# A change to a kernel

A Trainium2 kernel in raw Bass. Each change is traced through the code before it is run; then its result is given, and at the end why.

## The inputs

From the reference program:

~~~python
kernel_name = 'mk_prb_d1_jaxref_r4_9d34b8'
_drawn_inputs = setup_inputs
def setup_inputs(seed: int=0):
    np.random.seed(seed)
    _w = jnp.asarray
    def _L0_attn_setup():
        import jax, jax.numpy as jnp
        import numpy as np
        B, L, C, H, W = (4, 1024, 256, 16, 128)
        D = C // H
        STRIDE = W // 2
        def _local_attention(x, w_qkv, b_qkv, w_out, b_out):
            b, l, c = x.shape
            pad = -l % W
            x = jnp.pad(x, ((0, 0), (0, pad), (0, 0)))
            lp = l + pad
            qkv = (x @ w_qkv + b_qkv).reshape(b, lp, 3, H, D).transpose(2, 0, 3, 1, 4)
            q, k, v = (qkv[0], qkv[1], qkv[2])
            nw = (lp - W) // STRIDE + 1
            idx = jnp.arange(nw)[:, None] * STRIDE + jnp.arange(W)[None, :]
            qw = q[:, :, idx, :]
            kw = k[:, :, idx, :]
            vw = v[:, :, idx, :]
            scores = jnp.einsum('bhnqd,bhnkd->bhnqk', qw, kw) / jnp.sqrt(jnp.float32(D))
            probs = jax.nn.softmax(scores, axis=-1)
            ow = jnp.einsum('bhnqk,bhnkd->bhnqd', probs, vw)
            o = ow.transpose(0, 2, 3, 1, 4).reshape(b, nw * W, c)
            o = o @ w_out + b_out
            return o[:, :l, :]
        key = jax.random.key(seed)
        k0, k1, k2 = jax.random.split(key, 3)
        s = 0.02
        return {'x': jax.random.normal(k0, (B, L, C), jnp.float32), 'w_qkv': jax.random.normal(k1, (C, 3 * C), jnp.float32) * s, 'b_qkv': jnp.zeros((3 * C,), jnp.float32), 'w_out': jax.random.normal(k2, (C, C), jnp.float32) * s, 'b_out': jnp.zeros((C,), jnp.float32)}
    _L0_attn_in = _L0_attn_setup()
    def _L0_ffn_setup():
        import jax, jax.numpy as jnp
        import numpy as np
        TOP_K = 2
        key = jax.random.key(seed)
        k1, k2, k3, k4 = jax.random.split(key, 4)
        B, T, D, H, E = (2, 512, 256, 512, 8)
        x = jax.random.normal(k1, (B, T, D), dtype=jnp.float32)
        w12 = jax.random.normal(k2, (E, 2 * H, D), dtype=jnp.float32) * D ** (-0.5)
        w3 = jax.random.normal(k3, (E, D, H), dtype=jnp.float32) * H ** (-0.5)
        gate_w = jax.random.normal(k4, (E, D), dtype=jnp.float32) * D ** (-0.5)
        return {'x': x, 'w12': w12, 'w3': w3, 'gate_w': gate_w}
    _L0_ffn_in = _L0_ffn_setup()
    _d = {'L0_attn_x': _L0_attn_in['x'], 'L0_attn_w_qkv': _L0_attn_in['w_qkv'], 'L0_attn_b_qkv': _L0_attn_in['b_qkv'], 'L0_attn_w_out': _L0_attn_in['w_out'], 'L0_attn_b_out': _L0_attn_in['b_out'], 'L0_ffn_w12': _L0_ffn_in['w12'], 'L0_ffn_w3': _L0_ffn_in['w3'], 'L0_ffn_gate_w': _L0_ffn_in['gate_w']}
    _x0 = _d['L0_attn_x']
    _d['L0_attn_x'] = jax.random.normal(jax.random.fold_in(jax.random.key(seed), 1), (8, 512, 256), dtype=_x0.dtype)
    del _x0
    return _d
def setup_inputs(seed=0):
    import zlib
    import numpy as np
    out = dict(_drawn_inputs(seed))
    spreads = {'L0_attn_b_qkv': (0.0, 0.285), 'L0_attn_b_out': (0.0, 0.1)}
    factors = {'L0_attn_w_qkv': 7.014}
    for name, (base, spread) in spreads.items():
        noise = np.random.default_rng([zlib.crc32(name.encode()), seed]).standard_normal(out[name].shape)
        drawn = base * np.exp(spread * noise) if base else spread * noise
        out[name] = jnp.asarray(drawn.astype(out[name].dtype))
    for name, factor in factors.items():
        out[name] = (out[name] * factor).astype(out[name].dtype)
    return out
~~~

## The kernel

This version passes the check below. Parts that the changes do not touch are left out, as marked.

~~~python
# ... lines 1 to 4 stand in the diff
F32 = mybir.dt.float32
BF16 = mybir.dt.bfloat16
F32R = mybir.dt.float32r
I32 = mybir.dt.int32
U32 = mybir.dt.uint32
# ... lines 10 to 15 stand in the diff
TB = L // P
NT = B * TB
H, HD = 16, 16
WIN, STRIDE = 128, 64
NWIN = L // WIN
SPAN = STRIDE * (NWIN - 1) + WIN
HH = H // 2
UNITS = 2 * NWIN
HQ = HH // 2
# ... lines 25 to 27 left out
SLOT_TILES = (2 * B * L + E * (P - 1)) // P
XS_TILES = SLOT_TILES + 1
KT = 2 * NT
DUMP_ROW = 2 * B * L
EARLY = 4
LATE = 6
PLACES_POOL = 48
LAST = B - 1
EXTRA = 2
WE = NC_D * 2 * FH + FC * D
EPS = 1e-5
BANK = 512
FAR = -3.0e38
ROUND = 1.5 * 2.0 ** 23
Q_LEVELS = (0, 0, 1, 0, 2, 1)
K_LEVELS = (0, 1, 0, 2, 0, 1)
NLEV = len(Q_LEVELS)
STK = NLEV * HD
BLOCKS = (0, 2, 1, 3)
# ... lines 47 to 72 stand in the diff
def layer(nc, x, wqkv, bqk, bv, wout, bout, gate, wexp, out):
    with ExitStack() as ctx:
        def sb(name, shape, dt=F32):
            return ctx.enter_context(nc.sbuf_tensor(name, shape, dt))
# ... lines 77 to 79 left out
        def sem(name):
            return ctx.enter_context(nc.semaphore(name))
        xn_dram = nc.dram_tensor("xn_scratch", (B * L, D), F32, kind="Internal").ap()
        ys_dram = nc.dram_tensor("ys_scratch", (DUMP_ROW + SLOT_TILES * P, D), F32, kind="Internal").ap()
        pd_dram = nc.dram_tensor("parts_scratch", (B, NPART, 2, H, HD, SPAN), BF16, kind="Internal").ap()
        xt_dram = nc.dram_tensor("xt_scratch", (B, P, NC_D, SPAN), F32, kind="Internal").ap()
        rows_dram = nc.dram_tensor("rows_scratch", (EXTRA * L, D), F32, kind="Internal").ap()
# ... lines 87 to 114 stand in the diff
        REST = WORK[:, at:at + SPAN]
        at += SPAN
        XNT = WORK[:, at:at + NC_D * SPAN].rearrange("p (c t) -> p c t", c=NC_D)
        at += NC_D * SPAN
        PT = WORK[:, at:at + 4 * BANK].rearrange("p (r n) -> p r n", r=4)
        assert at + 4 * BANK <= 4928
        at = 0
        def work(n):
            nonlocal at
            at += n
            assert at <= 4928
            return WORK[:, at - n:at]
# ... lines 127 to 136 stand in the diff
            at += n
            assert at <= E * WE
            v = WALL[:, at - n:at]
            return v if dt == F32 else v.bitcast(dt)
        at = EARLY * WE
# ... lines 142 to 155 left out
        at = LATE * WE
# ... lines 157 to 163 left out
        EJF = temp(XS_TILES)
        CF = temp(E + NINT)
# ... lines 166 to 168 left out
        LANE = CF[:, n:n + P]
        KTI = CF[:, n + P:n + P + KT]
        LANE_OWN = CF[:, n + P + KT:n + P + KT + 1]
        DUMP = CF[:, n + P + KT + 1:n + P + KT + 1 + XS_TILES]
        SLOTF = temp(KT).rearrange("p (k t) -> p k t", k=2)
        TILE, IN_TILE, TMPS = (temp(KT) for _ in range(3))
# ... lines 175 to 186 stand in the diff
        YG = WALL[:, 0:2 * NT * D].rearrange("p (t k d) -> p t k d", k=2, d=D)
        XR = WALL[:, 2 * NT * D:].rearrange("p (t d) -> p t d", d=D)
        PS = ctx.enter_context(nc.psum_tensor("PS", [P, 8 * BANK], F32))
        def bank(k, n=1):
# ... lines 191 to 196 stand in the diff
        FIRST_STEP = NT // 4
        BV_BANK = bank(1)[:, NT * E:NT * E + D]
# ... lines 199 to 203 left out
        consts_in = sem("consts_in")
        consts_made = sem("consts_made")
# ... lines 206 to 210 left out
        values_taken = sem("values_taken")
        temps_done = sem("temps_done")
        xt_out = sem("xt_out")
        xnt_in = sem("xnt_in")
# ... lines 215 to 225 left out
        t_full, t_free = sem("t_full"), sem("t_free")
        w_full, w_free = sem("w_full"), sem("w_free")
        s_full, s_free = sem("s_full"), sem("s_free")
# ... lines 229 to 234 stand in the diff
        parts_out = sem("parts_out")
        stack_in = [[sem(f"stack_in{par}_{half}") for half in range(2)] for par in range(2)]
# ... lines 237 to 239 left out
        y_stored = sem("y_stored")
# ... lines 241 to 250 left out
        rest_in = [sem("rest_in0"), sem("rest_in1")]
        extra_in = [sem("extra_in0"), sem("extra_in1")]
        extra_ready = sem("extra_ready")
        pool_step = sem("pool_step")
# ... lines 255 to 266 stand in the diff
        def low_part(eng, j, k, half):
            weights = weights_of(eng, j, half)
            eng.wait_ge(high_ready[half], j + 1)
            eng.tensor_tensor(out=WS[:, 1 - k, half, 1], in0=weights, in1=WS[:, 1 - k, half, 0].bitcast(F32),
                              op=ALU.subtract).then_inc(low_ready[half], 1)
        @block.sync
        def _(sp):
            xv = x.rearrange("(t p) d -> p t d", p=P)
            for g in range(4):
                sp.dma_start(XN[:, 8 * g:8 * g + 8, :], xv[:, 8 * g:8 * g + 8, :]).then_inc(x_in[g], 16)
            nv = xn_dram.rearrange("(t p) d -> p t d", p=P)
            for g in range(4):
                sp.wait_ge(xn_ready, 8 * g + 8)
# ... lines 280 to 286 stand in the diff
                        sp.wait_ge(parts_ready, nb * 4 + (2 * half + i + 1))
                        for l in range(NPART):
                            sp.dma_start(of(l, blk // 2, half), PARTS[:, l, blk, :]).then_inc(parts_out, 16)
                def back(half):
                    sp.wait_ge(parts_out, nb * PARTS_OUT + (2 if at_once else half + 1) * (PARTS_OUT // 2))
                    for k, stack, levels in ((0, QS, Q_LEVELS), (1, KS, K_LEVELS)):
                        for l in range(NLEV):
                            sp.dma_start(stack[HD * l:HD * l + HD, par, half * HH:(half + 1) * HH],
                                         of(levels[l], k, half).rearrange("(h d) t -> d h t", d=HD)
                                         ).then_inc(stack_in[par][half], 16)
                out_(0)
                if at_once:
                    out_(1)
                back(0)
                if not at_once:
                    out_(1)
                back(1)
            stacks(0, 0, at_once=True)
# ... lines 305 to 339 stand in the diff
            send(LAST)
            sp.wait_ge(out_done, 16 * B)
        @block.gpsimd
        def _(pool):
            made = 0
            def one(ins):
                nonlocal made
                made += 1
                ins.then_inc(consts_made, 1)
                pool.wait_ge(consts_made, made)
# ... lines 350 to 354 left out
            for part in range(2):
                one(pool.affine_select(out=SEL[:], in_=SEL[:], compare_op=ALU.not_equal, fill=1.0, base=-HH * part,
                                       pattern=[[-1, HH], [0, P]], channel_multiplier=1))
            one(pool.memset(ONES, 1.0))
# ... lines 359 to 365 stand in the diff
            one(pool.iota(INTS[:, 0:E], [[-1, E]], base=E, channel_multiplier=0))
# ... lines 367 to 380 left out
            step = Count()
            def link(ins):
                ins.then_inc(pool_step, 1)
                pool.wait_ge(pool_step, step.add())
# ... lines 385 to 427 left out
                pool.wait_ge(y_out[k], 16 * ((SLOT_TILES + 1 - k) // 2))
# ... lines 429 to 438 stand in the diff
            act.sem_inc(probs_ready, 2)
# ... lines 440 to 443 left out
            def take_part(blk, bk, full, n):
                if blk == 0:
                    wait_some(act, parts_out, c["NB"].now() * PARTS_OUT)
# ... lines 447 to 457 left out
            for i in range(NT // 2):
# ... lines 459 to 465 left out
                at = xt_at(2 * i)
# ... lines 467 to 470 left out
                if i == FIRST_STEP:
                    act.wait_ge(consts_in, 80)
                    for n, blk in enumerate(BLOCKS):
                        take_part(blk, FIRST_BANK[blk], first_full, n + 1)
                if i % 2 == 0 and i:
                    src = i // 2 - 1
                    act.wait_ge(tok_free, i)
                    if src:
                        act.dma_start(xt_dram[src], XT[:, :, xt_at(src * TB):xt_at(src * TB) + SPAN]).then_inc(xt_out, 16)
            act.wait_ge(tok_free, NT // 2)
# ... lines 481 to 499 stand in the diff
            def rows_back(b):
# ... lines 501 to 519 stand in the diff
                        act.wait_ge(early_done, 1)
                        act.wait_ge(xt_out, 16 * (B - 1))
                        for e in range(EARLY, LATE):
                            load_expert(e)
                    if first == 1 and u == 4:
# ... lines 525 to 534 stand in the diff
            for stage in range(2):
                if stage == 0:
# ... lines 537 to 553 stand in the diff
                    if used is not None:
# ... lines 555 to 562 left out
                act.wait_ge(probs_ready, c["ST"].now() + 2)
# ... lines 564 to 600 left out
                act.wait_ge(high_ready[1], XS_TILES)
                act.sem_inc(phase_done, 1)
# ... lines 603 to 610 stand in the diff
            def tt(o, a, b, op):
                return dve.tensor_tensor(out=o, in0=a, in1=b, op=op)
            def ts(o, a, s1, s2, op0, op1):
                return dve.tensor_scalar(out=o, in0=a, scalar1=s1, scalar2=s2, op0=op0, op1=op1)
            def red(o, a, op, **kw):
                return dve.tensor_reduce(out=o, in_=a, axis=AX_X, op=op, **kw)
# ... lines 617 to 623 left out
            def variance(g):
                lo, hi = 8 * g, 8 * g + 8
# ... lines 626 to 644 left out
            def normalise(g):
                lo, hi = 8 * g, 8 * g + 8
# ... lines 647 to 652 left out
                link(tt(rs, rs, tmp, ALU.mult))
# ... lines 654 to 659 stand in the diff
                    variance(g + 1)
                normalise(g)
            dve.wait_ge(consts_made, CONSTS)
            link(dve.tensor_copy(REV, CF[:, 0:E]))
            dve.wait_ge(consts_in, 80)
            for k in range(NC_D):
                dve.tensor_copy(BVB[:, k, :], BV[:, k:k + 1].to_broadcast([P, P])).then_inc(bv_ready, 1)
            def split(n, first=False):
                blk = BLOCKS[n]
                wait_some(dve, parts_ready, c["QK"].now())
                dve.wait_ge(part0_ready, c["QK"].add())
                dve.wait_ge(*((first_full, n + 1) if first else (w_full, c["W"].add())))
                bk = FIRST_BANK[blk] if first else W_BANK
                rest = dve.scalar_tensor_tensor(out=REST, in0=bk[:, 0:SPAN], scalar=BQK[:, blk:blk + 1],
# ... lines 674 to 676 left out
                else:
                    rest.then_inc(w_free, 1)
                    dve.wait_ge(w_free, c["W"].now() + 1)
                link(dve.tensor_copy(PARTS[:, 1, blk, :], REST))
# ... lines 681 to 688 stand in the diff
                    link(red(most, scores, ALU.max))
# ... lines 690 to 699 left out
                tt(MASK[:, ts_, :], oh1, oh2, ALU.add).then_inc(mask_ready, 1)
                tt(PA[:, ts_], M2[:, ts_], M1[:, ts_], ALU.subtract).then_inc(gap_ready, 1)
            for n in range(4):
                split(n, True)
# ... lines 704 to 711 stand in the diff
            dve.wait_ge(ranks_full, 1)
# ... lines 713 to 725 left out
            link(tt(EXC, INC, TOT, ALU.subtract))
# ... lines 727 to 739 stand in the diff
            link(tt(CMP, inc[:, :, NT - 1:NT].to_broadcast([P, E, NT]), TH.unsqueeze(1).to_broadcast([P, E, NT]),
# ... lines 741 to 745 left out
            dve.sem_inc(bases_ready, 1)
# ... lines 747 to 761 stand in the diff
                total = row(t, XR)
# ... lines 763 to 766 left out
            def project(rest, b, n):
                if rest is not None:
                    total = row(b * TB + n, XR)
                    link(tt(total, total, BOUT[:], ALU.add))
                    weigh(b * TB + n)
                    dve.wait_ge(r_full, c["R"].add())
                    tt(row(b * TB + n), R_BANK[:, 0:D], total, ALU.add).then_inc(r_free, 1)
                else:
                    dve.wait_ge(r_full, c["R"].add())
                    tt(row(b * TB + n), R_BANK[:, 0:D], BOUT[:], ALU.add).then_inc(r_free, 1)
# ... lines 777 to 782 left out
            def tags(q):
# ... lines 784 to 787 left out
                tt(TAG[:, s, 0, :], hit, wide(KTI[:, s], XS_TILES), ALU.mult).then_inc(tags_made, 1)
                ts(TAG[:, s, 1, :], hit, LANE_OWN, None, ALU.mult, ALU.bypass).then_inc(tags_made, 1)
# ... lines 790 to 796 stand in the diff
                link(dve.tensor_copy(MAP.rearrange("p v j -> p (v j)"), MAP_BANK))
                dve.sem_inc(map_taken, 1)
                hi, lo = MAP[:, 0, :], MAP[:, 1, :]
                link(dve.scalar_tensor_tensor(out=MA, in0=hi, scalar=float(P), in1=lo, op0=ALU.mult, op1=ALU.add))
                link(ts(MB, hi, 0.0, float(P), ALU.is_gt, ALU.mult))
# ... lines 802 to 817 stand in the diff
                    if not last:
                        if u < 4:
# ... lines 820 to 826 stand in the diff
                    if not (last and u >= UNITS - 2):
                        take_max()
                    if first == 0 and u >= 3:
                        if u == 3:
                            dve.wait_ge(tiles_ready, 2)
                        tags(u - 3)
                    if first == 1 and u < 2:
                        tags(5 + u)
# ... lines 835 to 865 stand in the diff
                def hidden(j, k):
                    dve.wait_ge(tanh_ready, j + 1)
                    dve.scalar_tensor_tensor(out=HID[:, k, :], in0=HID[:, k, :], scalar=1.0, in1=bank(2 * k),
                                             op0=ALU.add, op1=ALU.mult).then_inc(g_done, 1)
                    dve.wait_ge(g_done, j + 3)
                    dve.wait_ge(h2_full, j + 1)
                    tt(HID[:, k, :], HID[:, k, :], bank(2 * k + 1), ALU.mult).then_inc(hid_done, 1)
# ... lines 873 to 889 left out
                dve.wait_ge(low_ready[1], XS_TILES)
                dve.sem_inc(phase_done, 1)
# ... lines 892 to 898 stand in the diff
                for ch in range(NC_D):
# ... lines 900 to 906 left out
            pe.wait_ge(consts_made, 2)
# ... lines 908 to 950 left out
            mm(bank(0)[:, NT * E:2 * NT * E], ONES, MASK.rearrange("p t e -> p (t e)")).then_inc(ranks_full, 1)
            def scores(par, u):
                n, half = u // 2, u % 2
                wait_some(pe, s_free, c["S"].now())
# ... lines 955 to 959 left out
                c["S"].add()
# ... lines 961 to 967 stand in the diff
                w = slice(n * STRIDE, n * STRIDE + WIN)
                pe.wait_ge(t_free, c["T"].now())
                for q in range(2):
                    pe.wait_ge(probs_ready, c["ST"].now() + 1)
# ... lines 972 to 978 left out
            def weighted(u, behind):
                n, half = u // 2, u % 2
                if half == 0:
# ... lines 982 to 1003 stand in the diff
                last.then_inc(r_full, 1)
                c["R"].add()
# ... lines 1006 to 1017 stand in the diff
                for q in range(8):
                    pe.wait_ge(tags_made, 2 * q + 2)
                    for s in range(q * PIECE, (q + 1) * PIECE):
# ... lines 1021 to 1030 stand in the diff
                        if u < 4:
                            queries_keys(BLOCKS[u])
                        else:
                            values(u - 4)
                    if u in (1, UNITS - 1):
                        weighted(u - 1, 2)
                    if not (last and u == UNITS - 1):
                        shift_row()
                    if 1 < u < UNITS - 1:
                        weighted(u - 1, 2)
# ... lines 1041 to 1049 stand in the diff
                    if first == 1 and u == 2:
# ... lines 1051 to 1075 stand in the diff
                pe.wait_ge(t_free, c["T"].now())
                pe.wait_ge(w_free, c["W"].now() + 1)
                pe.wait_ge(s_free, c["S"].now())
                pe.wait_ge(probs_ready, c["ST"].now() + 2)
# ... lines 1080 to 1106 left out
                def down(j, at):
                    pe.wait_ge(ht_free, j + 2)
                    pe.wait_ge(ys_ready, j + 1)
                    for f in range(FC):
                        last = mm(bank(7)[:, 0:D], HTS[:, f, :],
                                  WALL[:, bass.ds(at + 2 * NC_D * FH + f * D, D)], f == 0, f == FC - 1)
                    last.then_inc(y_full, 1)
# ... lines 1114 to 1120 left out
                with pe.Fori(0, SLOT_TILES // 2) as i:
                    for k in range(2):
                        j = 2 * i + k
                        up(j + 1, 1 - k, 0)
                        at = expert(j)
# ... lines 1126 to 1137 left out
def kernel(**inputs):
    import numpy as np
    import concourse.bacc as bacc
    from concourse.bass_utils import run_bass_kernel_spmd
# ... lines 1142 to 1155 stand in the diff
    }
    arrays = {f"in_{k}": np.ascontiguousarray(v) for k, v in arrays.items()}
# ... lines 1158 to 1164 left out
~~~

## The check

Each version is built for the chip and then run in the instruction-level simulator with its race detector on. The run must end, and the outputs must be finite and agree with the reference within bounds. A version can fail by a data race, a semaphore race, a deadlock, NaN or inf, wrong values, a read of memory that it has not written, or a refusal by the build. The simulator fills memory that was never written with NaN and refuses most reads of bytes that still belong to an earlier tile.

## Change 1, to the kernel above

~~~diff
--- before.py
+++ after.py
@@ -1,4 +1,4 @@
-from contextlib import ExitStack, contextmanager
+from contextlib import ExitStack
 from functools import partial
 import concourse.bass as bass
 from concourse import mybir
@@ -10,6 +10,7 @@
 ALU = mybir.AluOpType
 ACT = mybir.ActivationFunctionType
 AX_X = mybir.AxisListType.X
+AX_XY = mybir.AxisListType.XY
 P = 128
 B, L, D = 8, 512, 256
 NC_D = D // P
@@ -47,26 +48,17 @@
 CHUNKS = 4
 NPART = 3
 PARTS_OUT = 4 * NPART * 16
-MID_PAIRS = (B - 4) // 2
+GROUP = 32
+PLACES_A = 36
+SWAP = [(i + HD) % GROUP for i in range(GROUP)]
 class Count:
-    def __init__(self, start=0, per=0):
-        self.base, self.n, self.per = start, 0, per
+    def __init__(self, start=0):
+        self.n = start
     def add(self, k=1):
         self.n += k
-        return self.base + self.n
+        return self.n
     def now(self, less=0):
-        return self.base + (self.n - less)
-@contextmanager
-def loop(eng, times, *counts):
-    starts = [c.now() for c in counts]
-    with eng.Fori(0, times) as i:
-        for c, s in zip(counts, starts):
-            c.base, c.n = i * c.per + s, 0
-        yield i
-        for c in counts:
-            assert c.n == c.per, (c.n, c.per)
-    for c, s in zip(counts, starts):
-        c.base, c.n = s + times * c.per, 0
+        return self.n - less
 def wait_some(eng, sem, value):
     if not (isinstance(value, int) and value == 0):
         eng.wait_ge(sem, value)
@@ -87,28 +79,26 @@
         WS = shared("WS", [P, 2, 2, 2, NC_D, FH], F32R)
         XN = sb("XN", [P, NT, D])
         WALL = sb("WALL", [P, E * WE])
-        QS = sb("QS", [STK, 2, H, SPAN], BF16)
+        QALL = sb("QS", [P, 2, H, SPAN], BF16)
+        QS = QALL[0:STK]
+        EJ = QALL[STK:STK + 1, 0, 0, 0:2 * XS_TILES].bitcast(I32)
         KS = sb("KS", [STK, 2, H, SPAN], BF16)
         XTS = shared("XTS", [P, 2, 2, NC_D, P], F32R)
         WORK = sb("WORK", [P, 4928])
-        VW = sb("VW", [P, NWIN, H, HD + 1])
+        VW = sb("VW", [P, NWIN, HH, 3 * HD])
         WQKV = sb("WQKV", [P, NC_D, 3 * D])
         WOUT = sb("WOUT", [P, NC_D, D])
         BOUT = sb("BOUT", [P, D])
-        BQK = sb("BQK", [P, 4])
         IDF = sb("IDF", [P, P])
         IDB = sb("IDB", [P, P], BF16)
         SEL = sb("SEL", [STK, HH, P], BF16)
-        OSB = sb("OSB", [P, H, HD])
+        SIDE = sb("SIDE", [P, D])
         OTS = sb("OTS", [P, NC_D, P])
-        MNEG = sb("MNEG", [P, HH])
-        MH = sb("MH", [P, STK], BF16)
+        SMALL = sb("SMALL", [P, 4 + HH + 2])
+        BQK, MNEG, LOW, HIGH = (SMALL[:, a:b] for a, b in ((0, 4), (4, 4 + HH), (4 + HH, 5 + HH), (5 + HH, 6 + HH)))
+        MH = sb("MH", [P, 2 * HH], BF16)
         NEGM = sb("NEGM", [STK, 2, P], BF16)
-        RDEN = sb("RDEN", [P, H])
         PW = sb("PW", [P, 2, NT])
-        GIDX = sb("GIDX", [P, XS_TILES], U32)
-        SIDX = sb("SIDX", [P, XS_TILES], U32)
-        EJ = sb("EJ", [1, XS_TILES], I32)
         nq = 4 * SPAN // 2
         PARTS = WORK[:, 0:NPART * nq].bitcast(BF16).rearrange("p (l k t) -> p l k t", l=NPART, k=4)
         at = NPART * nq
@@ -127,10 +117,12 @@
         work(4 * D)
         XS = work(2 * D).rearrange("p (b n) -> p b n", b=2)
         HTS = work(FH).rearrange("p (c n) -> p c n", c=FC)
+        GIDX = work(XS_TILES).bitcast(U32)
+        SIDX = work(XS_TILES).bitcast(U32)
         assert at <= NPART * nq + SPAN
         at = NPART * nq + 3 * SPAN + 2 * BANK
         HID = work(2 * FH).rearrange("p (b n) -> p b n", b=2)
-        YS = (OSB[:].rearrange("p h d -> p (h d)"), OTS[:].rearrange("p c n -> p (c n)"))
+        YS = (SIDE[:], OTS[:].rearrange("p c n -> p (c n)"))
         at = 0
         def temp(n, dt=F32):
             nonlocal at
@@ -175,12 +167,17 @@
         HIT = CMPJ.rearrange("p j e -> p (j e)").bitcast(BF16).rearrange("p (s j) -> p s j", j=XS_TILES)
         flat = XN[:].rearrange("p t d -> p (t d)")
         TAG = flat[:, 4 * D:22 * D].bitcast(BF16).rearrange("p (s v j) -> p s v j", v=2, j=XS_TILES)
-        PLACE_A = flat[:, 22 * D:32 * D].bitcast(BF16).rearrange("p (s m) -> p s m", m=P)
-        PLACE_B = temp((KT - 40) * P // 2, BF16).rearrange("p (s m) -> p s m", m=P)
+        PLACE_A = flat[:, 22 * D:31 * D].bitcast(BF16).rearrange("p (s m) -> p s m", m=P)
+        DENS = flat[:, 31 * D:32 * D]
+        PLACE_B = temp((KT - PLACES_A) * P // 2, BF16).rearrange("p (s m) -> p s m", m=P)
         MAP = temp(2 * XS_TILES).rearrange("p (v j) -> p v j", v=2)
         MA, MB = temp(XS_TILES), temp(XS_TILES)
         def place(s):
-            return PLACE_A[:, s, :] if s < 40 else PLACE_B[:, s - 40, :]
+            return PLACE_A[:, s, :] if s < PLACES_A else PLACE_B[:, s - PLACES_A, :]
+        def values_of(n):
+            return VW[:, n].rearrange("p h (k d) -> p k h d", k=3)[:, 0:3:2]
+        def values_in(bk):
+            return bk.rearrange("p (k h d) -> p k h d", k=2, d=HD)
         def xt_at(t):
             return ((0 if t < TB else 1 + (t // TB - 1) % 2) * TB + t % TB) * P
         assert 2 * NT * D + NT * D == E * WE
@@ -191,6 +188,7 @@
             return PS[:, k * BANK:(k + n) * BANK]
         S_BANKS = bank(0, 2)
         ST_BANK = (bank(2), bank(3))
+        O_FIRST, O_SECOND = bank(4)[:, 0:D], bank(4)[:, D:2 * D]
         O_BANK, T_BANK, W_BANK, R_BANK = bank(4), bank(5), bank(6), bank(7)
         TOK_BANK = (bank(5), bank(6))
         FIRST_BANK = (bank(2), bank(3), bank(4), bank(7))
@@ -229,6 +227,8 @@
         mh_ready = sem("mh_ready")
         st_full, probs_ready = sem("st_full"), sem("probs_ready")
         o_full, o_free = sem("o_full"), sem("o_free")
+        sides_ready, turned_ready = sem("sides_ready"), sem("turned_ready")
+        masks_made = sem("masks_made")
         r_full, r_free = sem("r_full"), sem("r_free")
         part0_ready = sem("part0_ready")
         parts_ready = sem("parts_ready")
@@ -255,12 +255,9 @@
         out_done = sem("out_done")
         dve_step = sem("dve_step")
         block = ctx.enter_context(nc.Block())
-        def pair_counts():
-            return dict(T=Count(0, 2 * (UNITS + NWIN)), W=Count(0, 2 * 8), S=Count(0, 2 * UNITS),
-                        ST=Count(0, 4 * UNITS), O=Count(0, 2 * NWIN), R=Count(0, 2 * NWIN),
-                        NB=Count(0, 2), QK=Count(0, 8))
+        def counts():
+            return {k: Count() for k in ("T", "W", "S", "ST", "O", "R", "NB", "QK")}
         CONSTS = 22
-        PAIR_STEPS = 2 * (UNITS + NWIN + 4 + 3 * NWIN)
         def weights_of(eng, j, half):
             at = eng.value_load(EJ[0:1, bass.ds(j, 1)], min_val=0, max_val=E - 1) * WE
             return WALL[:, bass.ds(at, 2 * NC_D * FH)].rearrange("p (c h n) -> p c h n", c=NC_D, h=2)[:, :, half, :]
@@ -280,7 +277,7 @@
                 sp.dma_start(nv[:, 8 * g:8 * g + 8, :], XN[:, 8 * g:8 * g + 8, :]).then_inc(xn_out, 16)
             def stacks(nb, par, at_once=False):
                 def of(l, k, half):
-                    return pd_dram[bass.ds(nb, 1), l, k, half * HH:(half + 1) * HH].rearrange("o h d t -> (o h d) t")
+                    return pd_dram[nb, l, k, half * HH:(half + 1) * HH].rearrange("h d t -> (h d) t")
                 def out_(half):
                     for i in range(2):
                         blk = BLOCKS[2 * half + i]
@@ -305,35 +302,38 @@
             def load_tokens(b, first=False):
                 if not first:
                     sp.wait_ge(w_full, b * 8)
-                sp.dma_start(XNT, xt_dram[bass.ds(b + 1, 1)].rearrange("o p c t -> (o p) c t")).then_inc(xnt_in, 16)
+                sp.dma_start(XNT, xt_dram[b + 1]).then_inc(xnt_in, 16)
             sp.wait_ge(xt_out, 16 * (B - 1))
             load_tokens(0, True)
             sp.wait_ge(first_full, 4 + NWIN)
             rv = rows_dram.rearrange("(t p) d -> p t d", p=P)
             ov = out.rearrange("(t p) d -> p t d", p=P)
-            def begin(b, par):
-                sp.wait_ge(r_free, b * NWIN + 1)
-                stacks(b + 1, 1 - par)
+            def begin(b):
+                if b:
+                    sp.wait_ge(probs_ready, 2 * UNITS * b + 2)
+                stacks(b + 1, (b + 1) % 2)
             def send(b):
                 sp.wait_ge(r_free, b * NWIN + (NWIN + 1))
-                t = bass.ds(b * TB, TB)
+                t = slice(b * TB, (b + 1) * TB)
                 sp.dma_start(ov[:, t, :], XN[:, t, :]).then_inc(out_done, 16)
-            for b in range(EXTRA):
-                begin(b, b % 2)
-                load_tokens(b + 1)
+            def keep(b):
                 sp.wait_ge(r_free, (b + 1) * NWIN + 1)
                 t = slice(b * TB, (b + 1) * TB)
                 sp.dma_start(rv[:, t, :], XN[:, t, :]).then_inc(rows_out, 16)
+            begin(0)
+            load_tokens(1)
+            begin(1)
+            keep(0)
+            load_tokens(2)
+            keep(1)
             sp.wait_ge(rows_out, 16 * EXTRA)
-            with sp.Fori(0, MID_PAIRS) as i:
-                for par in range(2):
-                    b = 2 * i + (EXTRA + par)
-                    begin(b, par)
+            for b in range(EXTRA, LAST):
+                begin(b)
+                if b > EXTRA:
+                    send(b - 1)
+                if b < LAST - 1:
                     load_tokens(b + 1)
-                    send(b)
-            b = LAST - 1
-            begin(b, 0)
-            send(b)
+            send(LAST - 1)
             for k in range(EXTRA):
                 sp.wait_ge(extra_ready, (k + 1) * TB)
                 sp.dma_start(ov[:, k * TB:(k + 1) * TB, :], XR[:, k * TB:(k + 1) * TB, :]).then_inc(out_done, 16)
@@ -359,7 +359,7 @@
             one(pool.affine_select(out=BEFORE, in_=ONES, compare_op=ALU.is_gt, fill=0.0, base=0,
                                    pattern=[[1, P]], channel_multiplier=-1))
             one(pool.memset(VW[:], 1.0))
-            one(pool.memset(MH[:], 0.0))
+            one(pool.memset(NEGM[:], 0.0))
             one(pool.memset(ONE8, 1.0))
             one(pool.memset(RMASK, 1.0))
             one(pool.memset(RMASK.rearrange("p (e t) -> p e t", e=E)[:, :, 0:1], 0.0))
@@ -429,10 +429,10 @@
             pool.sem_inc(y_stored, 1)
         @block.scalar
         def _(act):
-            c = pair_counts()
+            c = counts()
             act.dma_start(GW, gate).then_inc(gate_in, 16)
             act.dma_start(WQKV[:], wqkv).then_inc(consts_in, 16)
-            act.dma_start(BQK[:], bqk).then_inc(consts_in, 16)
+            act.dma_start(BQK, bqk).then_inc(consts_in, 16)
             act.dma_start(BV, bv).then_inc(consts_in, 16)
             act.dma_start(WOUT[:], wout).then_inc(consts_in, 16)
             act.dma_start(BOUT[:], bout).then_inc(consts_in, 16)
@@ -481,19 +481,21 @@
             act.dma_start(xt_dram[B - 1], XT[:, :, xt_at((B - 1) * TB):xt_at((B - 1) * TB) + SPAN]).then_inc(xt_out, 16)
             act.wait_ge(gap_ready, 2)
             act.activation(E2, PA, ACT.Exp).then_inc(e2_ready, 1)
-            c["T"].add(1)
+            act.wait_ge(masks_made, 2)
             def exps(u, q):
                 act.wait_ge(st_full, c["ST"].add())
                 act.activation(PT[:, 2 * (u % 2) + q, :], ST_BANK[q], ACT.Exp, scale=SCALE).then_inc(probs_ready, 1)
-            def take_turned():
-                act.wait_ge(t_full, c["T"].add())
-                act.activation(OTS[:], T_BANK[:, 0:D].rearrange("p (c n) -> p c n", c=NC_D), ACT.Copy
-                               ).then_inc(t_free, 1)
+            def sides():
+                n = c["O"].add()
+                act.wait_ge(o_full, n)
+                wait_some(act, turned_ready, n - 1)
+                act.activation(SIDE[:], O_SECOND, ACT.Copy, scale=HIGH).then_inc(sides_ready, 1)
+                act.activation(DENS, O_FIRST, ACT.Copy, scale=HIGH).then_inc(sides_ready, 1)
             xv = x.rearrange("(t p) d -> p t d", p=P)
             rv = rows_dram.rearrange("(t p) d -> p t d", p=P)
             yv = ys_dram[0:DUMP_ROW].rearrange("(k t p) d -> p t k d", k=2, p=P)
             def rest(b, done):
-                t = bass.ds(b * TB, TB)
+                t = slice(b * TB, (b + 1) * TB)
                 act.dma_start(XR[:, t, :], xv[:, t, :]).then_inc(done, 16)
                 for k in range(2):
                     act.dma_start(YG[:, t, k, :], yv[:, t, k, :]).then_inc(done, 16)
@@ -501,19 +503,21 @@
                 t = slice(b * TB, (b + 1) * TB)
                 act.dma_start(XN[:, t, :], rv[:, t, :]).then_inc(extra_in[b], 16)
                 rest(b, extra_in[b])
-            def batch(first=None, last=False):
+            def batch(first=None, again=False, last=False):
                 for u in range(UNITS):
-                    if u % 2 == 1 and u > 1:
-                        take_turned()
+                    if again and u == 1:
+                        act.wait_ge(y_stored, 1)
+                        for b in (EXTRA, EXTRA + 1):
+                            rest(b, rest_in[b % 2])
                     if u > 0:
                         exps(u, 1)
-                    if not (last and u == UNITS - 1):
-                        c["T"].add(1)
                     if not last:
                         if u < 4:
                             take_part(BLOCKS[u], W_BANK, w_full, c["W"].add())
                         else:
                             c["W"].add(1)
+                    if u in (2, 4, 6):
+                        sides()
                     if u < UNITS - 1:
                         exps(u + 1, 0)
                     if first == 0 and u == 0:
@@ -525,10 +529,9 @@
                         act.wait_ge(map_done, 1)
                         for e in range(LATE, E):
                             load_expert(e)
+                sides()
                 if not last:
                     exps(0, 0)
-                take_turned()
-                if not last:
                     exps(0, 1)
             exps(0, 0)
             exps(0, 1)
@@ -537,17 +540,12 @@
                     for b in range(EXTRA):
                         batch(first=b)
                 else:
-                    act.wait_ge(y_stored, 1)
-                    rest(EXTRA, rest_in[0])
-                    with loop(act, MID_PAIRS, c["T"], c["W"], c["ST"], c["NB"]) as i:
-                        for par in range(2):
-                            rest(2 * i + (EXTRA + 1 + par), rest_in[1 - par])
-                            batch()
-                    rest(LAST, rest_in[1])
-                    rows_back(0)
-                    batch()
-                    rows_back(1)
-                    batch(last=True)
+                    for b in range(EXTRA, B):
+                        if EXTRA < b < LAST:
+                            rest(b + 1, rest_in[(b + 1) % 2])
+                        if b >= LAST - 1:
+                            rows_back(b - (LAST - 1))
+                        batch(again=b == EXTRA, last=b == LAST)
                     break
                 def high_part(j, k, half, used=None):
                     weights = weights_of(act, j, half)
@@ -603,8 +601,8 @@
                 act.wait_ge(phase_done, 3)
         @block.vector
         def _(dve):
-            c = pair_counts()
-            step = Count(0, 0)
+            c = counts()
+            step = Count()
             def link(ins):
                 ins.then_inc(dve_step, 1)
                 dve.wait_ge(dve_step, step.add())
@@ -654,6 +652,10 @@
                 for t in range(lo, hi):
                     ts(XN[:, t, :], XN[:, t, :], MEAN[:, t:t + 1], RS[:, t:t + 1], ALU.subtract, ALU.mult
                        ).then_inc(xn_ready, 1)
+            dve.wait_ge(consts_made, 2)
+            spread = IDF[:].rearrange("p (g k d) -> p k g d", k=2, d=HD)
+            for k, mask in enumerate((LOW, HIGH)):
+                dve.tensor_reduce(out=mask, in_=spread[:, k], axis=AX_XY, op=ALU.add).then_inc(masks_made, 1)
             variance(0)
             for g in range(4):
                 if g < 3:
@@ -681,8 +683,7 @@
                 tt(PARTS[:, 2, blk, :], REST, PARTS[:, 1, blk, :], ALU.subtract).then_inc(parts_ready, 1)
             def take_values(n):
                 dve.wait_ge(w_full, c["W"].add())
-                dve.tensor_copy(VW[:, n, :, 0:HD], W_BANK[:, 0:D].rearrange("p (h d) -> p h d", d=HD)
-                                ).then_inc(w_free, 1)
+                dve.tensor_copy(values_of(n), values_in(W_BANK[:, 0:D])).then_inc(w_free, 1)
             def route(half):
                 ts_ = slice(half * HALF, (half + 1) * HALF)
                 def top(scores, most, one_hot):
@@ -704,8 +705,8 @@
             route(0)
             route(1)
             dve.wait_ge(first_full, 4 + NWIN)
-            for n in range(0, NWIN, 2):
-                dve.tensor_copy(VW[:, n:n + 2, :, 0:HD], TOK_BANK[n // 2].rearrange("p (n h d) -> p n h d", n=2, d=HD)
+            for n in range(NWIN):
+                dve.tensor_copy(values_of(n), values_in(TOK_BANK[n // 2][:, (n % 2) * D:(n % 2 + 1) * D])
                                 ).then_inc(values_taken, 1)
             dve.wait_ge(bv_full, 1)
             link(tt(BOUT[:], BOUT[:], BV_BANK, ALU.add))
@@ -727,13 +728,13 @@
             def take_max():
                 wait_some(dve, mh_ready, c["S"].now())
                 dve.wait_ge(s_full, c["S"].add())
-                red(MNEG[:], S_BANKS.rearrange("p (h k) -> p h k", k=WIN), ALU.max, negate=True).then_inc(s_free, 1)
+                red(MNEG, S_BANKS.rearrange("p (h k) -> p h k", k=WIN), ALU.max, negate=True).then_inc(s_free, 1)
                 dve.wait_ge(s_free, c["S"].now())
-                link(dve.tensor_copy(MH[:, 0:HH], MNEG[:]))
-                tt(MH[:, HH:2 * HH], MNEG[:], MH[:, 0:HH], ALU.subtract).then_inc(mh_ready, 1)
+                link(dve.tensor_copy(MH[:, 0:HH], MNEG))
+                tt(MH[:, HH:2 * HH], MNEG, MH[:, 0:HH], ALU.subtract).then_inc(mh_ready, 1)
             def take_negm(k):
                 dve.wait_ge(t_full, c["T"].add())
-                dve.tensor_copy(NEGM[:, k, :], T_BANK[0:STK, 0:P // 2].bitcast(BF16)).then_inc(t_free, 1)
+                dve.tensor_copy(NEGM[0:2 * HH, k, :], T_BANK[0:2 * HH, 0:P // 2].bitcast(BF16)).then_inc(t_free, 1)
             take_max()
             take_negm(0)
             take_max()
@@ -747,15 +748,19 @@
             link(tt(CMPJ, INCT.unsqueeze(1).to_broadcast([P, XS_TILES, E]), wide(JI), ALU.is_le))
             link(red(EJF, CMPJ, ALU.add))
             link(ts(EJF, EJF, float(E - 1), None, ALU.min, ALU.bypass))
-            link(dve.tensor_copy(EJ[:], EJF[0:1, :]))
+            link(dve.tensor_copy(EJ, EJF[0:1, :]))
             dve.sem_inc(temps_done, 1)
             def norm():
-                dve.wait_ge(o_free, c["O"].now() + 1)
-                dve.wait_ge(o_full, c["O"].add())
-                o = O_BANK[:, 0:H * (HD + 1)].rearrange("p (h d) -> p h d", d=HD + 1)
-                link(dve.reciprocal(out=RDEN[:], in_=o[:, :, HD]))
-                tt(OSB[:], o[:, :, 0:HD], RDEN[:].unsqueeze(2).to_broadcast([P, H, HD]), ALU.mult
-                   ).then_inc(o_free, 1)
+                n = c["O"].add()
+                dve.wait_ge(sides_ready, 2 * n)
+                link(dve.scalar_tensor_tensor(out=SIDE[:], in0=O_FIRST, scalar=LOW, in1=SIDE[:],
+                                              op0=ALU.mult, op1=ALU.add))
+                dve.scalar_tensor_tensor(out=DENS, in0=O_SECOND, scalar=LOW, in1=DENS,
+                                         op0=ALU.mult, op1=ALU.add).then_inc(o_free, 1)
+                dve.wait_ge(o_free, n + 1)
+                link(dve.stream_shuffle(DENS, DENS, SWAP))
+                link(dve.reciprocal(out=DENS, in_=DENS))
+                tt(OTS[:].rearrange("p c n -> p (c n)"), SIDE[:], DENS, ALU.mult).then_inc(turned_ready, 1)
             def row(t, of=XN):
                 return of[:, bass.ds(t, 1), :].rearrange("p o d -> p (o d)")
             def weigh(t):
@@ -790,7 +795,7 @@
                 if q:
                     dve.wait_ge(tags_made, 2 * q)
             def places():
-                tt(PLACE_B[:, PLACES_POOL - 40:, :], LANE.unsqueeze(1).to_broadcast([P, KT - PLACES_POOL, P]),
+                tt(PLACE_B[:, PLACES_POOL - PLACES_A:, :], LANE.unsqueeze(1).to_broadcast([P, KT - PLACES_POOL, P]),
                    wide(IN_TILE[:, PLACES_POOL:], P), ALU.is_equal).then_inc(places_made, KT - PLACES_POOL)
             def take_map():
                 dve.wait_ge(map_full, 1)
@@ -802,16 +807,20 @@
                 link(tt(MA, MA, MB, ALU.subtract))
                 link(ts(MB, hi, float(NT), float(B * L), ALU.is_gt, ALU.mult))
                 link(tt(MB, MA, MB, ALU.subtract))
-                link(dve.tensor_copy(GIDX[:], MB))
-                link(dve.scalar_tensor_tensor(out=MB, in0=hi, scalar=0.0, in1=DUMP, op0=ALU.is_equal, op1=ALU.mult))
-                link(tt(MB, MA, MB, ALU.add))
-                link(dve.tensor_copy(SIDX[:], MB))
+                link(dve.scalar_tensor_tensor(out=MAP[:, 1, :], in0=hi, scalar=0.0, in1=DUMP, op0=ALU.is_equal,
+                                              op1=ALU.mult))
+                link(tt(MA, MA, MAP[:, 1, :], ALU.add))
+            def finish_map():
+                link(dve.tensor_copy(GIDX, MB))
+                link(dve.tensor_copy(SIDX, MA))
                 dve.sem_inc(map_done, 1)
-            def batch(b, par, first=None, rest=None, last=False):
+            def ends(b):
+                return b in (EXTRA - 1, LAST)
+            def batch(b, first=None, rest=None):
+                last = b == LAST
+                pending = b and not ends(b - 1)
                 for u in range(UNITS):
-                    if u % 2 == 1 and u > 1:
-                        c["T"].add(1)
-                    if rest is not None and u == 2:
+                    if b == EXTRA and u == 0:
                         dve.wait_ge(y_stored, 1)
                     if not (last and u == UNITS - 1):
                         take_negm((u + 1) % 2)
@@ -820,7 +829,7 @@
                             split(u)
                         elif u < 6:
                             take_values(u - 4)
-                    if u in (2, 4, 6):
+                    if u in (2, 4, 6) or (u == 0 and pending):
                         norm()
                     if u == 6 and not last:
                         take_values(2)
@@ -835,31 +844,31 @@
                         (places if u == 0 else partial(tags, 7))()
                     if first == 1 and u == 2:
                         take_map()
+                    if first == 1 and u == 3:
+                        finish_map()
                     if u == 3:
                         dve.wait_ge(xn_out, 64)
                         if rest is not None:
-                            dve.wait_ge(rest_in[par], rest)
+                            dve.wait_ge(rest_in[b % 2], rest)
+                    if u == 1 and pending:
+                        project(rest, b - 1, NWIN - 1)
                     if u % 2 == 1 and u > 1:
                         project(rest, b, u // 2 - 1)
                     if last:
                         extra(u)
-                norm()
                 if not last:
+                    dve.wait_ge(o_full, NWIN * (b + 1))
                     take_values(3)
-                c["T"].add(1)
-                project(rest, b, NWIN - 1)
+                if ends(b):
+                    norm()
+                    project(rest, b, NWIN - 1)
             for stage in range(2):
                 if stage == 0:
                     for b in range(EXTRA):
-                        batch(b, b % 2, first=b)
+                        batch(b, first=b)
                 else:
-                    step.per = PAIR_STEPS
-                    with loop(dve, MID_PAIRS, step, c["T"], c["W"], c["S"], c["O"], c["R"], c["QK"]) as i:
-                        for par in range(2):
-                            batch(2 * i + (EXTRA + par), par, rest=48 * i + 48)
-                    step.per = 0
-                    batch(LAST - 1, 0, rest=48 * MID_PAIRS + 48)
-                    batch(LAST, 1, rest=48 * MID_PAIRS + 48, last=True)
+                    for b in range(EXTRA, B):
+                        batch(b, rest=48 * (b // 2))
                     break
                 low_part(dve, 0, 0, 0)
                 dve.wait_ge(r_free, c["R"].now() + 1)
@@ -892,7 +901,7 @@
                 dve.wait_ge(phase_done, 3)
         @block.tensor
         def _(pe):
-            c = pair_counts()
+            c = counts()
             def mm(o, a, b, start=True, stop=True):
                 return pe.matmul(o, a, b, start=start, stop=stop)
             def project_block(o, blk, xt, full):
@@ -961,7 +970,7 @@
             def shift_row():
                 pe.wait_ge(mh_ready, c["S"].now())
                 wait_some(pe, t_free, c["T"].now())
-                pe.transpose(T_BANK[0:STK, 0:P // 2].bitcast(BF16), MH[:], IDB[:]).then_inc(t_full, 1)
+                pe.transpose(T_BANK[0:2 * HH, 0:P // 2].bitcast(BF16), MH[:], IDB[:]).then_inc(t_full, 1)
                 c["T"].add()
             def shifted(par, u):
                 n, half = u // 2, u % 2
@@ -982,22 +991,15 @@
                     pe.wait_ge(o_free, c["O"].now() + 1)
                 pe.wait_ge(probs_ready, c["ST"].now() + 2 - behind)
                 for h in range(HH):
-                    hh = half * HH + h
-                    last = mm(O_BANK[:, hh * (HD + 1):(hh + 1) * (HD + 1)],
-                              PT[:, 2 * (u % 2) + h // HQ, (h % HQ) * WIN:(h % HQ + 1) * WIN], VW[:, n, hh, :])
+                    group, chunk = h % HQ, h // HQ
+                    at = half * D + chunk * P
+                    last = mm(O_BANK[group * GROUP:(group + 1) * GROUP, at:at + P], VW[:, n, h, half * HD:half * HD + 2 * HD],
+                              PT[:, 2 * (u % 2) + chunk, group * WIN:(group + 1) * WIN])
                 if half:
                     last.then_inc(o_full, 1)
                     c["O"].add()
-            def turn():
-                pe.wait_ge(o_free, c["O"].now() + 1)
-                pe.wait_ge(t_free, c["T"].now())
-                for ch in range(NC_D):
-                    last = pe.transpose(T_BANK[:, ch * P:(ch + 1) * P],
-                                        OSB[:].rearrange("p h d -> p (h d)")[:, ch * P:(ch + 1) * P], IDF[:])
-                last.then_inc(t_full, 1)
-                c["T"].add()
-            def project(tfree):
-                pe.wait_ge(t_free, tfree)
+            def project():
+                pe.wait_ge(turned_ready, c["R"].now() + 1)
                 pe.wait_ge(r_free, c["R"].now() + 1)
                 for ch in range(NC_D):
                     last = mm(R_BANK[:, 0:D], OTS[:, ch, :], WOUT[:, ch, :], ch == 0, ch == NC_D - 1)
@@ -1006,12 +1008,11 @@
             for half in range(2):
                 pe.wait_ge(stack_in[0][half], 2 * NLEV * 16)
             pe.wait_ge(ranks_taken, 1)
-            pe.wait_ge(values_taken, NWIN // 2)
+            pe.wait_ge(values_taken, NWIN)
             scores(0, 0)
             shift_row()
             scores(0, 1)
             shifted(0, 0)
-            loads = Count(2 * NLEV * 16, 2 * NLEV * 16)
             def slot_map():
                 pe.wait_ge(r_free, c["R"].now() + 1)
                 pe.wait_ge(places_made, KT)
@@ -1021,10 +1022,9 @@
                         last = mm(MAP_BANK, place(s), TAG[:, s, :, :].rearrange("p v j -> p (v j)"),
                                   s == 0, s == KT - 1)
                 last.then_inc(map_full, 1)
-            def batch(b, par, first=None, last=False):
+            def batch(b, first=None):
+                par, last, ends = b % 2, b == LAST, b in (EXTRA - 1, LAST)
                 for u in range(UNITS):
-                    if u % 2 == 1 and u > 1:
-                        turn()
                     if not last:
                         if u == 0:
                             pe.wait_ge(xnt_in, b * 16 + 16)
@@ -1041,9 +1041,7 @@
                     if u < UNITS - 2:
                         scores(par, u + 2)
                     elif not last:
-                        if u == UNITS - 2 and par == 1:
-                            loads.add(2 * NLEV * 16)
-                        pe.wait_ge(stack_in[1 - par][u - (UNITS - 2)], loads.now())
+                        pe.wait_ge(stack_in[1 - par][u - (UNITS - 2)], 2 * NLEV * 16 * ((b + 1) // 2 + 1))
                         scores(1 - par, u + 2 - UNITS)
                     if u < UNITS - 1:
                         shifted(par, u + 1)
@@ -1051,25 +1049,20 @@
                         slot_map()
                     if first == 1 and u == 3:
                         pe.wait_ge(map_taken, 1)
-                    if u % 2 == 1 and u > 1:
-                        project(c["T"].now(0 if last and u == UNITS - 1 else 1))
+                    if u % 2 == 1 and (u > 1 or (b and b != EXTRA)):
+                        project()
                 weighted(UNITS - 1, 0)
                 if not last:
                     shifted(1 - par, 0)
-                turn()
-                project(c["T"].now())
+                if ends:
+                    project()
             for stage in range(2):
                 if stage == 0:
                     for b in range(EXTRA):
-                        batch(b, b % 2, first=b)
-                        if b % 2 == 1:
-                            loads.base, loads.n = loads.now(), 0
+                        batch(b, first=b)
                 else:
-                    with loop(pe, MID_PAIRS, c["T"], c["W"], c["S"], c["ST"], c["O"], c["R"], loads) as i:
-                        for par in range(2):
-                            batch(2 * i + (EXTRA + par), par)
-                    batch(LAST - 1, 0)
-                    batch(LAST, 1, last=True)
+                    for b in range(EXTRA, B):
+                        batch(b)
                     break
                 pe.wait_ge(r_full, c["R"].now())
                 pe.wait_ge(o_free, c["O"].now() + 1)
@@ -1142,14 +1135,15 @@
     x, w_qkv, b_qkv, w_out, b_out, w12, w3, gate_w = (np.asarray(inputs[n]) for n in _NAMES)
     def down(w):
         return w.reshape(-1, P, w.shape[-1]).transpose(1, 0, 2).reshape(P, -1)
+    order, turn = (2, NC_D, HQ, HD, D), (1, 2, 0, 3, 4)
     w12_t = w12.transpose(0, 2, 1).reshape(E, NC_D, P, 2 * FH).transpose(2, 0, 1, 3).reshape(P, E, -1)
     w3_t = w3.transpose(0, 2, 1).reshape(E, FC, P, D).transpose(2, 0, 1, 3).reshape(P, E, -1)
     arrays = {
         "x": x.reshape(B * L, D),
         "wqkv": down(w_qkv),
         "bqk": b_qkv[:2 * D].reshape(4, P).T,
-        "bv": b_qkv[2 * D:].reshape(NC_D, P).T,
-        "wout": down(w_out),
+        "bv": b_qkv[2 * D:].reshape(order[:-1]).transpose(turn[:-1]).reshape(NC_D, P).T,
+        "wout": down(w_out.reshape(order).transpose(turn).reshape(D, D)),
         "bout": np.broadcast_to(b_out, (P, D)),
         "gate": down(gate_w.T),
         "wexp": np.concatenate([w12_t, w3_t], axis=2).reshape(P, E * WE),
~~~

### Trace

1. The diff in order.
 - Imports, `AX_XY`, `GROUP`, `PLACES_A`, `SWAP`. `Count` loses its loop base and `loop` goes.
 - `QALL` [128,...], with `QS` as its first 96 rows and `EJ` on row 96.
 - `VW` gets 48 columns per head pair. `SIDE` replaces `OSB`. `SMALL` holds BQK, MNEG, LOW, HIGH.
 - `MH` becomes 16 wide. GIDX and SIDX move into WORK.
 - `PLACE_A` shrinks and `DENS = flat[:, 31 * D:32 * D]` (XN tile 31) appears.
 - Bank 4 is split into O_FIRST and O_SECOND. New semaphores: sides_ready, turned_ready, masks_made.
 - SP: unrolled batches, and `begin` waits on probs_ready. Pool: memset NEGM instead of MH.
 - ACT: `sides` replaces `take_turned`, and y_stored moves to u==1.
 - DVE: masks, `values_of`, new `norm`, `finish_map`, late last projection.
 - PE: transposed weighted product, no `turn`, new project waits. Host: wout and bv permuted.

2. Space in WORK. 4*D + 2*D + FH + 144 = 1024+512+512+144 = 2192 against NPART*nq + SPAN = 1920+320 = 2240, so the assert holds. GIDX and SIDX lie at 2048..2192, inside REST (1920..2240). Does `split` overwrite them? In batch 1, `split(3)` precedes `finish_map()` within u==3. The next split is in batch 2, after `if b == EXTRA and u == 0: dve.wait_ge(y_stored, 1)`, which follows all the Pool's y_out waits.

3. EJ. XS_TILES is 72 (SLOT_TILES 71), so 144 bf16 are 72 int32. The stack DMAs reach only rows up to STK=96, so row 96 belongs to EJ alone. `dve.tensor_copy(EJ, EJF[0:1, :])` writes it before temps_done.

4. The weighted product. For h, group = h%4 and chunk = h//4. The output goes to partitions 32*group, legal column tiles, and columns half*256+chunk*128, ending at 512. Half 0 takes columns 0:32 of VW (values, ones); half 1 takes 16:48 (ones, values). So LOW rows of O_FIRST and HIGH rows of O_SECOND are values, and the other two are denominators. SIDE and DENS combine them so, and SWAP rotates by 16 within 32, which aligns denominator with value. Every matmul has start=True and none accumulates, so cleared bits do no harm.

5. Host order. Head = half*8 + chunk*4 + group; `reshape(2,2,4,16,D)` with turn (1,2,0,3,4) yields (chunk, group, half, d), the row order of OTS. bv has the same order. The numbers agree.

6. Bank 4 accesses. ACT reads on o_full; DVE reads after `sides_ready, 2 * n`; PE rewrites after o_free n+1. The three are serial. SIDE is rewritten by ACT only after turned_ready n-1. OTS is rewritten by the next norm only after DVE's project has waited on r_full for the previous one. LOW and HIGH reach ACT through masks_made 2 and DVE through sides_ready.

7. Deadlock check. Batch 0: norm at u=2,4,6 and projects at 3,5,7; window 3 is normed at batch 1 u=0 and projected at u=1. PE projects at u=1 when `b and b != EXTRA`; DVE does so when `pending`, false for b=2. For b=1 and b=7 both finish at the end. `take_values(3)` waits o_full 4(b+1), which PE posts in `weighted(UNITS - 1, 0)` without needing that w_free. No cycle appears.

8. SP. `begin(b)` waits probs_ready 16b+2; with the initial 2, that is every exp through batch b-1, so reads of that stack parity are over. rest_in values are 48*(b//2): b=2 and 3 need 48, b=4 needs 96, matching the loads.

9. NEGM rows 16..95 are zeroed by Pool, covered by DVE's wait on CONSTS. MH is now wholly written by two 8-wide copies.

10. DENS. It is XN tile 31. Who still reads that tile when it is first written? SP stores it: `sp.dma_start(nv[:, 8 * g:8 * g + 8, :], XN[...]).then_inc(xn_out, 16)` for g=3 covers tiles 24..31. The first write is ACT's second activation in `sides()` at batch 0, u==2, after o_full 1 and masks_made 2. Does ACT meet xn_out? Its printed waits there are xt_out, early_done, w_full, parts_out and st_full, none of them xn_out.

11. Does DVE order it? `dve.wait_ge(xn_out, 64)` stands under `if u == 3`, while `norm()` runs at u == 2 and writes DENS (scalar_tensor_tensor, shuffle, reciprocal). Previously DVE's first XN rewrites, `project` row 0 and `tags(0)`, came at u==3 after it, and norm touched only OSB. The wait has not moved.

12. Does a chain through PE close it? o_full follows scores, which follow `stack_in[0]`, whose DMAs SP issued after the xn stores. The Trainium skill's DMA page says completion is not FIFO per issuing engine, and only the full completion semaphore shows that a transfer has landed. SP never waits on xn_out in its printed lines. Left-out lines (Pool's, early_done's producer, parts of DVE's routing) might carry such a wait, but none is printed. Hence no printed `xn_out` wait orders the DMA read of tile 31 before ACT's write, in batch 0.

13. After batch 0 the tile is safe: PLACE_A ends at 31*D, 36 slots of 64 words fill 9*D exactly, and row 31 is written by the last project only after the last DENS use.

14. Weighing. Layout, counts, space and semaphores close. The one access left in doubt is the DENS write at u==2 against the g=3 store, whose `xn_out` wait on DVE comes only at u==3. In time the store is long finished, so only the detector would speak, and it may be satisfied by an unseen wait. The forecast is a data race, with a pass nearly as likely.

Verdict before the run: it fails with a data race (chance of passing: 46 in 100).

### Result

The version passed the check.

## Why change 1 passed

A near version failed with a data race:

~~~text
RaceCondition: Single-core race (core 0)
WRITE(VW) without proper synchronization with prior op READ(VW) which is PE instruction #391, but this WRITE is only synchronized with PE instructions through #390.
Prior Instruction I-4612 :  PE Matmult wait:S[probs_ready]>=14 out=[dt.float32@PS_set+2304:[[4096, 32], [1, 128]]] in=[dt.float32@WORK_set+3904:[[4928, 128], [1, 128]], dt.float32@VW_set+784:[[1536, 128], [1, 32]]] start_tensor_calc=True stop_tensor_calc=True tile_size=(128, 32) tile_position=(0, 0) 
[cut]
~~~

From that version to this one:

~~~diff
--- before.py
+++ after.py
@@ -828,8 +828,10 @@
                         if u < 4:
                             split(u)
-                        elif u < 7:
+                        elif u < 6:
                             take_values(u - 4)
                     if u in (2, 4, 6) or (u == 0 and pending):
                         norm()
+                    if u == 6 and not last:
+                        take_values(2)
                     if not (last and u >= UNITS - 2):
                         take_max()
~~~

The tightest spot is the reuse of `VW` window 2. PE at u=6 issues `values(2)`, then `shift_row()`, and only then `weighted(5)`, which still reads window 2. DVE must therefore not overwrite that window on the strength of `w_full`.

Here `take_values(2)` stands under `if u == 6 and not last:`, after `norm()`. The changed `norm` waits `dve.wait_ge(sides_ready, 2 * n)`. ACT posts that after `act.wait_ge(o_full, n)`, and PE posts `o_full` on the last matmul of `weighted(5)`. For window 2 of batch 0, n is 3. The ACT detour thus still carries the order that DVE needs.

The near version had `elif u < 7:`, so the copy ran before `norm()`. Its message fits: `VW_set+784` is 2*384+16, window 2, head 0, half 1; `PS_set+2304` is bank 4 plus 256; `probs_ready` 14 is unit 5 of batch 0. The write was ordered only through #390, likely the transpose that `take_negm` had just awaited through `t_full`; #391 is then the first matmul of `weighted(5)`. The deciding rule comes from code and message: `w_full` covers PE only up to the `values` product.

No printed `xn_out` wait stands before the DENS write of batch 0; the run raised nothing there.

The trace in hindsight. Step 14 went wrong as a forecast. It turned the finding of steps 10 to 12, that no `xn_out` wait is printed before `sides()`, into a race, although step 12 itself allowed that left-out lines might order tile 31. The skill page's rule that completion is not FIFO per issuing engine was taken as the detector's rule, which nothing printed shows. The run reported no race on that pair; whether an unseen wait or the detector's handling of the queue closed it stays open, and the chip case is not run.

Step 11 is false where it puts `tags(0)` after the `xn_out` wait. In the printed code `tags(u - 3)` runs at u == 3 before `if u == 3: dve.wait_ge(xn_out, 64)`, behind `dve.wait_ge(tiles_ready, 2)`, and `TAG` lies in XN tiles 4 to 21. The earlier kernel, which passed, thus already rewrote XN before that wait. The old `norm` also wrote `RDEN`, not `OSB` alone, and in step 9 the second write of `MH` is a subtraction, not a copy.

No step visited the rewrite of `VW`. Step 7 touched `take_values(3)` only for deadlock and never asked which PE reads each `take_values` must follow. Comparing PE's order at u=6 with `norm()` standing before `take_values(2)` would have shown both the hazard and its closing wait. The counts in steps 2, 3, 5 and 8 hold on recount.

To carry over. When a change reroutes a wait through another engine, list the buffer rewrites that relied on the old wait and check that each still follows the last reader's completion, not merely the producer's semaphore. A missing printed wait on a DMA store is a doubt to weigh, not a finding, where the relevant lines are left out.
